# A change to a kernel

A Trainium2 kernel in raw Bass. Each change is traced through the code before it is run; then its result is given, and at the end why.

## The inputs

From the reference program:

~~~python
kernel_name = 'mk_xattn_ffn_d1_seqx_r4_3669d0'
~~~

The reference program's inputs, by name, type and shape:

~~~text
x: float32 [2, 512, 1024]
ctx_4096: float32 [2, 1024, 1024]
L0_xattn_x1_scale: float32 [1]
L0_xattn_x1_zp: float32 [1]
L0_xattn_x2_scale: float32 [1]
L0_xattn_x2_zp: float32 [1]
L0_ffn_W_base: float32 [1024, 1024]
L0_ffn_b_base: float32 [1024]
L0_ffn_W_router: float32 [8, 1024]
L0_ffn_A_stack: float32 [8, 16, 1024]
L0_ffn_B_stack: float32 [8, 1024, 16]
~~~

## The kernel

This version passes the check below. Parts that the changes do not touch are left out, as marked.

~~~python
from contextlib import ExitStack
import concourse.bass as bass
from concourse import mybir
P = 128
ALU = mybir.AluOpType
ACT = mybir.ActivationFunctionType
AX = mybir.AxisListType
F32 = mybir.dt.float32
F32R = mybir.dt.float32r
F16 = mybir.dt.float16
BF16 = mybir.dt.bfloat16
U8 = mybir.dt.uint8
I32 = mybir.dt.int32
U32 = mybir.dt.uint32
OFFSET = 1024.0
OFFSET_PAIR = 0x64006400
MIDDLE = 128.0
EPS = 1e-5
Y_SCALE = 1024.0
W_TOP = 16384.0
FLOOR = 1e-30
EXPONENT = 0x7F800000
RSQRT_SEED = float(0x5F3759DF)
SCALING = 2.0
def xattn_ffn(nc, x, ctx_kv, quant, w_t, bias, ar_t, b_t, out):
    B, S, D = x.shape
    T = B * S // P
    K = D // P
    ER = b_t.shape[0]
    EX = 8
    RANK = ER // EX
    AR = ar_t.shape[1] // K
    H = 512
# ... lines 34 to 39 stand in the diff
    x_tiles = x.rearrange("b (t p) d -> (b t) p d", p=P)
    out_tiles = out.rearrange("b (t p) d -> (b t) p d", p=P)
    ctx_tiles = ctx_kv.rearrange("b (k p) n -> (b k) p n", p=P)
    w_tiles = w_t.rearrange("(k p) n -> k p n", p=P)
    with ExitStack() as stack:
        def sb(name, shape, dt):
            return stack.enter_context(nc.sbuf_tensor(name, shape, dt))
        def sem(name):
            return stack.enter_context(nc.semaphore(name))
        xs = sb("xs", [P, T, D], F32)
        stage = sb("stage", [P, RING, D], F32)
        a2 = sb("a2", [P, N, D], F16)
        a1 = sb("a1", [P, T, D], F16)
        a1_t = sb("a1_t", [P, 4, K, P], F16)
        corr = sb("corr", [P, B, D], F32)
        bias_sb = sb("bias_sb", [P, D], F32)
        b_raw = sb("b_raw", [P, D], F32)
        w_hi = sb("w_hi", [P, K, D], F16)
        w_lo = sb("w_lo", [P, K, D], F16)
        ar_raw = sb("ar_raw", [P, K, AR], F32)
# ... lines 60 to 66 left out
        junk = sb("junk", [P, 2, D], BF16)
        hc = sb("hc", [P, ER], F32)
        hct_hi = sb("hct_hi", [P, P], F32R)
        hct_lo = sb("hct_lo", [P, P], F32R)
        ident = sb("ident", [P, P], F32)
        ident16 = sb("ident16", [P, P], F16)
        ones16 = sb("ones16", [P, 3 * P], F16)
        ones_b = sb("ones_b", [P, P], BF16)
        diag = sb("diag", [P, 3, P], BF16)
        expert_i = sb("expert_i", [P, EX], I32)
        expert = sb("expert", [P, EX], F32)
# ... lines 78 to 82 left out
        mvy = sb("mvy", [P, T, 2], F32)
        mvx = sb("mvx", [P, T, 2], F32)
        bnx = sb("bnx", [P, T, 2, 6], F32)
# ... lines 86 to 95 stand in the diff
        rowsum = sb("rowsum", [P, T], F32)
        row_term = sb("row_term", [P, T], F32)
        y_scale = sb("y_scale", [P, T], F32)
        y_bias = sb("y_bias", [P, T], F32)
# ... lines 100 to 104 left out
        c2 = sb("c2", [P, EX], F32)
        cw = sb("cw", [P, EX], F32)
        ps = stack.enter_context(nc.psum_tensor("ps", [P, 8, H], F32))
# ... lines 108 to 127 stand in the diff
        stage_in = [sem(f"stage_in{r}") for r in range(RING)]
        ar_in, b_in, bias_in = sem("ar_in"), sem("b_in"), sem("bias_in")
        stored = sem("stored")
        ident_ready, iota_ready, ident16_ready, ones_ready = (sem(n) for n in ("ident_ready", "iota_ready",
                                                                              "ident16_ready", "ones_ready"))
        a1_filled, a1_rest_filled, a2_first_filled, a2_filled = sem("a1_filled"), sem("a1_rest_filled"), sem("a2_first_filled"), sem("a2_filled")
        consts_ready = sem("consts_ready")
        vec_step = sem("vec_step")
        x_scaled, x_measured, x_quantised = (sem(n) for n in ("x_scaled", "x_measured", "x_quantised"))
# ... lines 137 to 148 stand in the diff
        y_scaled, y_ready, y_transposed = sem("y_scaled"), sem("y_ready"), sem("y_transposed")
        first_half_hi, first_half_lo = sem("first_half_hi"), sem("first_half_lo")
        yt_hi_ready, yt_lo_ready = sem("yt_hi_ready"), sem("yt_lo_ready")
        ar_done = sem("ar_done")
# ... lines 153 to 195 stand in the diff
            for i, (start, end) in enumerate(LAST_PIECES):
                sp.wait_ge(out_summed, T + i)
                sp.dma_start(out_tiles[T - 1][:, start:end], xs[:, T - 1, start:end]).then_inc(stored, 16)
            sp.wait_ge(stored, 16 * (T - 1 + len(LAST_PIECES)))
        @block.gpsimd
        def _(pool):
# ... lines 202 to 204 left out
            def then(ins):
                steps[0] += 1
                ins.then_inc(pool_step, 1)
                pool.wait_ge(pool_step, steps[0])
# ... lines 209 to 217 left out
            def scale_x(first, last):
                w = slice(first, last)
                pool.wait_ge(x_measured, last)
                inverse = inverse_roots(mvx, w)
                then(nc.gpsimd.tensor_scalar(q_scale[:, w], inverse, inv_s[:, 0:1], None, ALU.mult))
# ... lines 223 to 236 stand in the diff
                                    base=0, pattern=[[-1, P]], channel_multiplier=1).then_inc(ident_ready, 1)
            then(nc.gpsimd.memset(minus_half[:, :], -0.5))
            fill(a2[:, 4:8, :]).then_inc(a2_filled, 1)
            nc.gpsimd.iota(expert_i[:, :], pattern=[[1, EX]], base=0, channel_multiplier=0).then_inc(iota_ready, 1)
            fill(a1[:, 4:8, :]).then_inc(a1_rest_filled, 1)
            fill(a2[:, 8:16, :]).then_inc(a2_filled, 1)
# ... lines 243 to 253 stand in the diff
                if n < 4:
# ... lines 255 to 261 stand in the diff
                act.wait_ge(colsum_done, b + 1)
                nc.scalar.activation(corr[:, b, :].rearrange("p (h n) -> p h n", h=NH),
                                     ps[:, COLSUM_BANK:COLSUM_BANK + NH, :], ACT.Identity,
                                     bias=col_bias, scale=col_scale).then_inc(corr_ready, 1)
            def sum_row(t):
                act.wait_ge(x_quantised, t + 1)
                act.wait_ge(peaks_act, PEAKS)
                if t >= 2:
                    act.wait_ge(rows_summed, t - 1)
                nc.scalar.activation(junk[:, t % 2, :], a1[:, t, :], ACT.Copy, bias=-OFFSET - MIDDLE,
                                     accum_out=rowsum[:, t:t + 1]).then_inc(rows_summed, 1)
            def peaks_ar():
                act.wait_ge(ar_in, 16)
                nc.scalar.activation(junk[:, 0, :].rearrange("p (k c) -> p k c", k=K), ar_raw[:, :, 0:ER], ACT.Abs,
# ... lines 276 to 294 stand in the diff
                act.wait_ge(b_in, 16)
# ... lines 296 to 303 stand in the diff
                act.wait_ge(y_transposed, 1)
                for h, ready in ((0, first_half_hi), (1, yt_hi_ready)):
                    nc.scalar.activation(yt_hi[:, 0, h * K // 2:(h + 1) * K // 2, :].rearrange("p k c -> p (k c)"),
                                         ps[:, YT_BANKS.start + h, :], ACT.Copy).then_inc(ready, 1)
            def split_yt(t):
                act.wait_ge(y_transposed, t + 1)
                nc.scalar.activation(yt_hi[:, t % 2, :, :].rearrange("p (h k) c -> p h (k c)", h=2),
                                     ps[:, YT_BANKS, :], ACT.Copy).then_inc(yt_hi_ready, 1)
            def gate_weight(t):
                act.wait_ge(gate_diff, t + 1)
# ... lines 314 to 362 stand in the diff
        @block.vector
        def _(dve):
            steps = [0]
            def then(ins):
# ... lines 367 to 377 stand in the diff
            def statistics_x(t):
                dve.wait_ge(x0_half if t == 0 else x_in[t], 16)
                nc.vector.bn_stats(bnx[:, t, 0, :], xs[:, t, 0:H])
                dve.wait_ge(x_in[t], 16)
                then(nc.vector.bn_stats(bnx[:, t, 1, :], xs[:, t, H:D]))
                nc.vector.bn_aggr(mvx[:, t, :], bnx[:, t, :, :].rearrange("p a b -> p (a b)")).then_inc(x_measured, 1)
# ... lines 384 to 402 left out
            def quantise_x(t):
                if t == 4:
                    dve.wait_ge(a1_rest_filled, 1)
                dve.wait_ge(x_scaled, t + 1)
                nc.vector.tensor_scalar(low_bytes(a1[:, t, :]), xs[:, t, :], q_scale[:, t:t + 1],
                                        q_bias[:, t:t + 1], ALU.mult, ALU.add).then_inc(x_quantised, 1)
            def take_a1t(t):
                dve.wait_ge(a1_transposed, t + 1)
                if t >= 4:
                    dve.wait_ge(stage1_done, t - 3)
                nc.vector.tensor_scalar(a1_t[:, t % 4, :, :].rearrange("p k c -> p (k c)"),
                                        ps[:, a1_bank(t), :].bitcast(F16), minus_centre, None,
                                        ALU.add).then_inc(a1t_ready, 1)
            def sum_x1(t):
                dve.wait_ge(stage1_done, t + 1)
                dve.wait_ge(x_quantised, t + 1)
                nc.vector.scalar_tensor_tensor(
                    out=xs[:, t, :].rearrange("p (h n) -> p h n", h=NH),
# ... lines 421 to 465 stand in the diff
                                               in1=w_hi[:, k, :], op0=ALU.mult,
                                               op1=ALU.subtract).then_inc(w_lo_ready, 1)
            def split_b():
                dve.wait_ge(b_hi_ready, 1)
                nc.vector.tensor_tensor(b_lo[:, :], b_raw[:, :], b_hi[:, :].bitcast(F32),
                                        ALU.subtract).then_inc(b_lo_ready, 1)
            def split_first_yt():
                for h, hi_ready, lo_ready in ((0, first_half_hi, first_half_lo), (1, yt_hi_ready, yt_lo_ready)):
                    part = (slice(None), 0, slice(h * K // 2, (h + 1) * K // 2))
                    dve.wait_ge(hi_ready, 1)
                    nc.vector.tensor_tensor(yt_lo[part].rearrange("p k c -> p (k c)"), ps[:, YT_BANKS.start + h, :],
                                            yt_hi[part].rearrange("p k c -> p (k c)"),
                                            ALU.subtract).then_inc(lo_ready, 1)
            def split_yt(t):
                def halves(a):
                    return a.rearrange("p (h k) c -> p h (k c)", h=2)
                dve.wait_ge(yt_hi_ready, t + 1)
# ... lines 483 to 489 stand in the diff
                                        ALU.subtract).then_inc(gate_diff, 1)
                then(nc.vector.max_index(top_i[:, :], top[:, :], logits))
# ... lines 492 to 494 left out
                then(nc.vector.reciprocal(gate[:, 3:4], gate[:, 2:3]))
                nc.vector.tensor_scalar(c1[:, :], expert[:, :], top_f[:, 0:1], gate[:, 3:4], ALU.is_equal, ALU.mult)
                then(nc.vector.tensor_scalar(gate[:, 4:5], gate[:, 1:2], gate[:, 3:4], None, ALU.mult))
# ... lines 498 to 519 stand in the diff
                nc.vector.scalar_tensor_tensor(
                    out=xs[:, t, :].rearrange("p (h n) -> p h n", n=H),
                    in0=ps[:, OUT_BANK[t % 2]:OUT_BANK[t % 2] + NH, :], scalar=w_undo,
                    in1=xs[:, t, :].rearrange("p (h n) -> p h n", n=H),
# ... lines 524 to 531 stand in the diff
            nc.vector.reciprocal(inv_s[:, 0:1], prm[:, 0:1])
            nc.vector.reciprocal(inv_s[:, 2:3], prm[:, 2:3]).then_inc(consts_ready, 1)
# ... lines 534 to 540 left out
            nc.vector.tensor_scalar(row_shift, centre_1, MIDDLE, -float(D), ALU.subtract, ALU.mult)
            then(nc.vector.tensor_scalar(row_scale, z2c, s12, -1.0, ALU.mult, ALU.mult))
# ... lines 543 to 550 stand in the diff
            statistics_x(1)
            take_a1t(0)
            statistics_x(2)
# ... lines 554 to 616 stand in the diff
                dve.wait_ge(out_done, T + start // H)
                nc.vector.scalar_tensor_tensor(
                    out=xs[:, last, start:end],
                    in0=ps[:, OUT_BANK[1] + start // H, start % H:start % H + end - start],
                    scalar=w_undo, in1=xs[:, last, start:end],
# ... lines 622 to 631 stand in the diff
                last.then_inc(a1_transposed, 1)
            def column_sums(b, k):
                pe.wait_ge(ctx_ready, b * K + k + 1)
                for h in range(NH):
                    last = nc.tensor.matmul(ps[:, COLSUM_BANK + h, :], ones16[:, 0:P],
                                            a2[:, b * K + k, h * H:(h + 1) * H], start=k == 0, stop=k == K - 1)
                if k == K - 1:
                    last.then_inc(colsum_done, 1)
            def product(t, k):
                n = t // TB * K + k
                pe.wait_ge(ctx_ready, n + 1)
                for h in range(NH):
                    last = nc.tensor.matmul(ps[:, s1_bank(t) + h, :], a1_t[:, t % 4, k, :],
# ... lines 645 to 650 stand in the diff
                for k in range(K):
                    last = nc.tensor.transpose(ps[:, bank + k // 4, (k % 4) * P:(k % 4 + 1) * P],
                                               y[:, k * P:(k + 1) * P], ident[:, :])
# ... lines 654 to 662 stand in the diff
                    nc.tensor.matmul(dst, yt_hi[:, p, k, :], ar_lo[:, k, :], start=False, stop=False)
                    last = nc.tensor.matmul(dst, yt_lo[:, p, k, :], ar_hi[:, k, :], start=False, stop=k == K - 1)
                last.then_inc(ar_done, 1)
            def lora(t, halves=range(NH), stop=False):
                pe.wait_ge(hct_lo_ready, t + 1)
                for part, rhs in ((hct_hi, b_hi), (hct_hi, b_lo), (hct_lo, b_hi)):
                    for h in halves:
                        ins = nc.tensor.matmul(ps[:, OUT_BANK[t % 2] + h, :], part[:, :], rhs[:, h * H:(h + 1) * H],
# ... lines 671 to 748 stand in the diff
            last = T - 1
            pe.wait_ge(yt_lo_ready, T)
            narrow(last)
            pe.wait_ge(out_summed, last - 1)
# ... lines 753 to 758 left out
def kernel(x, ctx_4096, L0_xattn_x1_scale, L0_xattn_x1_zp, L0_xattn_x2_scale, L0_xattn_x2_zp,
# ... lines 760 to 763 left out
    D = x.shape[-1]
    experts, rank, _ = L0_ffn_A_stack.shape
# ... lines 766 to 783 left out
~~~

## The check

Each version is built for the chip and then run in the instruction-level simulator with its race detector on. The run must end, and the outputs must be finite and agree with the reference within bounds. A version can fail by a data race, a semaphore race, a deadlock, NaN or inf, wrong values, a read of memory that it has not written, or a refusal by the build. The simulator fills memory that was never written with NaN and refuses most reads of bytes that still belong to an earlier tile.

## Change 1, to the kernel above

~~~diff
--- before.py
+++ after.py
@@ -34,6 +34,7 @@
     NH = D // H
     N = B * K
     WARM_UP = 24
+    KEEP_WARM = (2, 5, 3)
     RING = 8
     TB = T // B
     assert ER == P and AR == ER + EX and NH == 2 and K == RING and T == 8 and B == 2
@@ -86,10 +87,11 @@
         rsx = sb("rsx", [P, 5, T], F32)
         minus_half = sb("minus_half", [P, T], F32)
         root = sb("root", [P, 3, T], F32)
-        peak = sb("peak", [P, 2 + K], F32)
+        peak = sb("peak", [P, 2 + K // 2], F32)
         top_w = sb("top_w", [P, 1], F32)
         power = sb("power", [P, 3], F32)
         scale = sb("scale", [P, 3], F32)
+        root_scale = sb("root_scale", [P, 3], F32)
         ar_undo = sb("ar_undo", [P, 1], F32)
         q_scale = sb("q_scale", [P, T], F32)
         q_bias = sb("q_bias", [P, T], F32)
@@ -108,20 +110,21 @@
         (s12, d1, z2c, col_scale, col_bias, row_scale, row_shift, centre_1, minus_centre, den_scale,
          w_undo, ratio) = (con[:, i:i + 1] for i in range(12))
         def s1_bank(t):
-            return 2 * (t % 2)
+            return 2 * (t % 2) if t < TB else 6
         def a1_bank(t):
-            return 4 + t % 2
+            return 4 + t % 2 if t < TB else 3
         def low_bytes(tile):
             return tile.bitcast(U8)[:, 0:2 * D:2]
+        def ar_cols(t, first, last):
+            return slice(2 * P * (t % 2) + first, 2 * P * (t % 2) + last)
         COLSUM_BANK = 6
-        PEAK_BANK = 6
-        PEAK_W_BANK = 4
+        WARM_BANK = 5
+        PEAK_BANK = 4
         YT_BANKS = slice(6, 8)
-        OUT_BANK = [0, 4]
+        OUT_BANK = [4, 0]
         AR_BANK = 2
-        HCT = slice(256, 256 + P)
         LAST_PIECES = ((0, H), (H, H + H // 2), (H + H // 2, D))
-        PEAKS = 2 + K
+        PEAKS = 2 + K // 2
         quant_in = sem("quant_in")
         x0_half = sem("x0_half")
         x_in = [sem(f"x_in{t}") for t in range(T)]
@@ -137,12 +140,11 @@
         a1_transposed, a1t_ready = sem("a1_transposed"), sem("a1t_ready")
         ctx_ready = sem("ctx_ready")
         stage1_done, x1_summed = sem("stage1_done"), sem("x1_summed")
-        colsum_done, corr_ready, x1_ready = sem("colsum_done"), sem("corr_ready"), sem("x1_ready")
+        colsum_done, corr_ready = sem("colsum_done"), sem("corr_ready")
+        x1_ready, x1_pool_ready = sem("x1_ready"), sem("x1_pool_ready")
         rows_summed = sem("rows_summed")
-        ar_diag_ready, ar_peaks_done = sem("ar_diag_ready"), sem("ar_peaks_done")
-        ar_scale_ready, ar_hi_ready, ar_lo_ready = sem("ar_scale_ready"), sem("ar_hi_ready"), sem("ar_lo_ready")
-        peaks_act = sem("peaks_act")
-        w_diag_ready, w_peaks_done, w_scale_ready = sem("w_diag_ready"), sem("w_peaks_done"), sem("w_scale_ready")
+        peaks_act, diag_ready, peaks_done = sem("peaks_act"), sem("diag_ready"), sem("peaks_done")
+        scale_ready, ar_hi_ready, ar_lo_ready = sem("scale_ready"), sem("ar_hi_ready"), sem("ar_lo_ready")
         w_hi_ready, w_lo_ready = sem("w_hi_ready"), sem("w_lo_ready")
         b_hi_ready, b_lo_ready = sem("b_hi_ready"), sem("b_lo_ready")
         y_measured, pool_step = sem("y_measured"), sem("pool_step")
@@ -153,43 +155,45 @@
         gate_diff, gate_exp, hc_ready = sem("gate_diff"), sem("gate_exp"), sem("hc_ready")
         hc_transposed, hct_hi_ready, hct_lo_ready = sem("hc_transposed"), sem("hct_hi_ready"), sem("hct_lo_ready")
         out_done, bias_added, out_summed = sem("out_done"), sem("bias_added"), sem("out_summed")
-        def staged(n):
-            return stage_in[n % RING], 16 * (n // RING + 1)
+        def ctx_staged(n):
+            return stage_in[n % RING], 16 if n < K else 48
+        def w_staged(k):
+            return stage_in[k], 32
         block = stack.enter_context(nc.Block())
         @block.sync
         def _(sp):
             def load_x(t):
                 sp.dma_start(xs[:, t, :], x_tiles[t]).then_inc(x_in[t], 16)
-            def load_staged(n):
-                if n >= RING:
-                    sp.wait_ge(ctx_ready, n - RING + 1)
-                src = ctx_tiles[n] if n < N else w_tiles[n - N]
-                sp.dma_start(stage[:, n % RING, :], src).then_inc(stage_in[n % RING], 16)
+            def load_ctx(n):
+                if n >= K:
+                    sp.wait_ge(w_lo_ready, n - K + 1)
+                sp.dma_start(stage[:, n % RING, :], ctx_tiles[n]).then_inc(stage_in[n % RING], 16)
+            def load_w(k):
+                sp.wait_ge(ctx_ready, k + 1)
+                sp.dma_start(stage[:, k, :], w_tiles[k]).then_inc(stage_in[k], 16)
             sp.dma_start(xs[:, 0, 0:H], x_tiles[0][:, 0:H]).then_inc(x0_half, 16)
             sp.dma_start(xs[:, 0, H:D], x_tiles[0][:, H:D]).then_inc(x_in[0], 16)
             for n in range(3):
-                load_staged(n)
+                load_ctx(n)
             load_x(1)
-            load_staged(3)
-            load_staged(4)
+            load_ctx(3)
+            load_ctx(4)
             load_x(2)
-            load_staged(5)
-            load_staged(6)
+            load_ctx(5)
+            load_ctx(6)
             load_x(3)
-            load_staged(7)
+            load_ctx(7)
+            sp.dma_start(ar_raw[:, :, :].rearrange("p k c -> p (k c)"), ar_t).then_inc(ar_in, 16)
+            for k in range(K):
+                load_w(k)
             load_x(4)
+            sp.dma_start(b_raw[:, :], b_t).then_inc(b_in, 16)
+            sp.dma_start(bias_sb[:, :], bias.partition_broadcast(P)).then_inc(bias_in, 16)
             load_x(5)
-            for n in range(8, 12):
-                load_staged(n)
             load_x(6)
             load_x(7)
-            for n in range(12, N):
-                load_staged(n)
-            sp.dma_start(ar_raw[:, :, :].rearrange("p k c -> p (k c)"), ar_t).then_inc(ar_in, 16)
-            for n in range(N, N + K):
-                load_staged(n)
-            sp.dma_start(b_raw[:, :], b_t).then_inc(b_in, 16)
-            sp.dma_start(bias_sb[:, :], bias.partition_broadcast(P)).then_inc(bias_in, 16)
+            for n in range(K, N):
+                load_ctx(n)
             for t in range(T - 1):
                 sp.wait_ge(out_summed, t + 1)
                 sp.dma_start(out_tiles[t], xs[:, t, :]).then_inc(stored, 16)
@@ -223,14 +227,32 @@
                 then(nc.gpsimd.tensor_tensor(root[:, 2, w], mvx[:, w, 0], q_scale[:, w], ALU.mult))
                 nc.gpsimd.tensor_scalar(q_bias[:, w], root[:, 2, w], -1.0, prm[:, 1:2], ALU.mult,
                                         ALU.add).then_inc(x_scaled, last - first)
-            def scale_y(first, last):
-                w = slice(first, last)
-                pool.wait_ge(y_measured, last)
+            def scale_y(t):
+                w = slice(t, t + 1)
+                pool.wait_ge(y_measured, t + 1)
                 inverse = inverse_roots(mvy, w)
                 then(nc.gpsimd.tensor_scalar(y_scale[:, w], inverse, Y_SCALE, None, ALU.mult))
                 then(nc.gpsimd.tensor_tensor(root[:, 2, w], mvy[:, w, 0], y_scale[:, w], ALU.mult))
-                nc.gpsimd.tensor_scalar(y_bias[:, w], root[:, 2, w], -1.0, None,
-                                        ALU.mult).then_inc(y_scaled, last - first)
+                nc.gpsimd.tensor_scalar(y_bias[:, w], root[:, 2, w], -1.0, None, ALU.mult).then_inc(y_scaled, 1)
+            def make_y(t):
+                pool.wait_ge(y_scaled, t + 1)
+                if t > 0:
+                    pool.wait_ge(y_transposed, t)
+                nc.gpsimd.tensor_scalar(y[:, :], xs[:, t, :], y_scale[:, t:t + 1], y_bias[:, t:t + 1], ALU.mult,
+                                        ALU.add).then_inc(y_ready, 1)
+            def add_corr(t):
+                pool.wait_ge(x1_summed, t + 1)
+                pool.wait_ge(corr_ready, t // TB + 1)
+                nc.gpsimd.tensor_tensor(xs[:, t, :], xs[:, t, :], corr[:, t // TB, :],
+                                        ALU.add).then_inc(x1_pool_ready, 1)
+            def add_bias(t):
+                pool.wait_ge(rows_summed, t + 1)
+                then(nc.gpsimd.tensor_scalar(row_term[:, t:t + 1], rowsum[:, t:t + 1], row_shift, row_scale,
+                                             ALU.add, ALU.mult))
+                pool.wait_ge(y_ready, t + 1)
+                pool.wait_ge(bias_in, 16)
+                nc.gpsimd.scalar_tensor_tensor(out=xs[:, t, :], in0=xs[:, t, :], scalar=row_term[:, t:t + 1],
+                                               in1=bias_sb[:, :], op0=ALU.add, op1=ALU.add).then_inc(bias_added, 1)
             nc.gpsimd.memset(ident[:, :], 0.0).then_inc(ident_ready, 1)
             pool.wait_ge(ident_ready, 1)
             nc.gpsimd.affine_select(out=ident[:, :], in_=ident[:, :], compare_op=ALU.not_equal, fill=1.0,
@@ -243,11 +265,25 @@
             pool.wait_ge(consts_ready, 1)
             scale_x(1, 2)
             scale_x(2, 4)
-            scale_x(4, 6)
-            scale_x(6, 8)
-            scale_y(0, 2)
+            scale_y(0)
+            make_y(0)
+            scale_y(1)
+            make_y(1)
+            add_corr(2)
+            add_corr(3)
+            scale_y(2)
+            add_bias(0)
+            scale_x(4, 5)
+            scale_y(3)
+            add_bias(1)
             for t in range(2, T):
-                scale_y(t, t + 1)
+                if 3 <= t < T - 1:
+                    scale_y(t + 1)
+                add_bias(t)
+                if t + 3 < T:
+                    scale_x(t + 3, t + 4)
+                if t + 2 < T:
+                    add_corr(t + 2)
         @block.scalar
         def _(act):
             def quantise_ctx(n):
@@ -255,7 +291,7 @@
                     act.wait_ge(a2_first_filled, n // 2 + 1)
                 elif n in (4, 8):
                     act.wait_ge(a2_filled, n // 4)
-                act.wait_ge(*staged(n))
+                act.wait_ge(*ctx_staged(n))
                 nc.scalar.activation(low_bytes(a2[:, n, :]), stage[:, n % RING, :], ACT.Identity,
                                      bias=prm[:, 3:4], scale=inv_s[:, 2:3]).then_inc(ctx_ready, 1)
             def make_corr(b):
@@ -276,19 +312,19 @@
                                      accum_out=peak[:, 0:1]).then_inc(peaks_act, 1)
                 nc.scalar.activation(junk[:, 1, 0:K * EX].rearrange("p (k c) -> p k c", k=K), ar_raw[:, :, ER:AR],
                                      ACT.Abs, accum_out=peak[:, 1:2]).then_inc(peaks_act, 1)
-            def peak_w(k):
-                act.wait_ge(*staged(N + k))
-                act.wait_ge(peaks_act, k + 1)
-                nc.scalar.activation(junk[:, k % 2, :], stage[:, k, :], ACT.Abs,
-                                     accum_out=peak[:, 2 + k:3 + k]).then_inc(peaks_act, 1)
+            def peak_of_two_w(i):
+                act.wait_ge(*w_staged(2 * i))
+                act.wait_ge(*w_staged(2 * i + 1))
+                act.wait_ge(peaks_act, i + 2)
+                nc.scalar.activation(junk[:, :, :], stage[:, 2 * i:2 * i + 2, :], ACT.Abs,
+                                     accum_out=peak[:, 2 + i:3 + i]).then_inc(peaks_act, 1)
             def split_ar():
-                act.wait_ge(ar_scale_ready, 1)
+                act.wait_ge(scale_ready, 1)
                 for cols, i in ((slice(0, ER), 0), (slice(ER, AR), 1)):
                     nc.scalar.activation(ar_hi[:, :, cols], ar_raw[:, :, cols], ACT.Identity,
                                          scale=scale[:, i:i + 1]).then_inc(ar_hi_ready, 1)
             def split_w(k):
-                act.wait_ge(*staged(N + k))
-                act.wait_ge(w_scale_ready, 1)
+                act.wait_ge(scale_ready, 1)
                 nc.scalar.activation(w_hi[:, k, :], stage[:, k, :], ACT.Identity,
                                      scale=scale[:, 2:3]).then_inc(w_hi_ready, 1)
             def split_b():
@@ -296,8 +332,7 @@
                 nc.scalar.activation(b_hi[:, :], b_raw[:, :], ACT.Copy).then_inc(b_hi_ready, 1)
             def make_y(t):
                 act.wait_ge(y_scaled, t + 1)
-                if t > 0:
-                    act.wait_ge(y_transposed, t)
+                act.wait_ge(y_transposed, t)
                 nc.scalar.activation(y[:, :], xs[:, t, :], ACT.Identity, bias=y_bias[:, t:t + 1],
                                      scale=y_scale[:, t:t + 1]).then_inc(y_ready, 1)
             def split_first_yt():
@@ -314,49 +349,43 @@
                 nc.scalar.activation(gate[:, 1:2], gate[:, 0:1], ACT.Exp, scale=ar_undo[:, 0:1]).then_inc(gate_exp, 1)
             def split_hct(t):
                 act.wait_ge(hc_transposed, t + 1)
-                nc.scalar.activation(hct_hi[:, :], ps[:, AR_BANK, HCT], ACT.Copy).then_inc(hct_hi_ready, 1)
+                nc.scalar.activation(hct_hi[:, :], ps[:, AR_BANK, ar_cols(t, 0, P)], ACT.Copy).then_inc(hct_hi_ready, 1)
             act.dma_start(prm[:, :], quant.partition_broadcast(P)).then_inc(quant_in, 16)
             act.wait_ge(ones_ready, 1)
             nc.scalar.activation(gate[:, 0:1], ones16[:, 0:1], ACT.Copy)
             act.wait_ge(quant_in, 16)
             act.wait_ge(consts_ready, 1)
-            for n in range(8):
+            for n in range(K):
                 quantise_ctx(n)
+            peaks_ar()
             act.wait_ge(consts_ready, 2)
             make_corr(0)
-            for n in range(8, N):
+            for i in range(K // 2):
+                peak_of_two_w(i)
+            split_first_yt()
+            for k in range(K):
+                split_w(k)
+            split_yt(1)
+            split_ar()
+            split_b()
+            for n in range(K, K + 6):
                 quantise_ctx(n)
-            peaks_ar()
-            for k in range(4):
-                peak_w(k)
+            gate_weight(0)
+            for n in range(K + 6, N):
+                quantise_ctx(n)
+            split_hct(0)
+            make_y(2)
+            gate_weight(1)
+            sum_row(0)
+            split_yt(2)
+            split_hct(1)
             make_corr(1)
-            peak_w(4)
-            make_y(0)
-            for k in range(5, K):
-                peak_w(k)
-            split_ar()
-            split_first_yt()
-            split_w(0)
-            split_w(1)
-            split_w(2)
-            make_y(1)
-            split_w(3)
-            split_w(4)
-            split_w(5)
-            gate_weight(0)
-            split_w(6)
-            split_w(7)
-            split_b()
-            split_yt(1)
-            split_hct(0)
-            sum_row(0)
             sum_row(1)
-            for t in range(1, T):
+            for t in range(2, T):
+                gate_weight(t)
                 if t + 1 < T:
                     make_y(t + 1)
-                gate_weight(t)
-                if t + 1 < T:
-                    sum_row(t + 1)
+                sum_row(t)
                 split_hct(t)
                 if t + 1 < T:
                     split_yt(t + 1)
@@ -367,11 +396,14 @@
                 steps[0] += 1
                 ins.then_inc(vec_step, 1)
                 dve.wait_ge(vec_step, steps[0])
+            def add_corr(t):
+                dve.wait_ge(x1_summed, t + 1)
+                dve.wait_ge(corr_ready, 1)
+                nc.vector.tensor_tensor(xs[:, t, :], xs[:, t, :], corr[:, 0, :], ALU.add).then_inc(x1_ready, 1)
+                dve.wait_ge(x1_ready, t + 1)
             def statistics_y(t):
-                dve.wait_ge(x1_summed, t + 1)
-                dve.wait_ge(corr_ready, t // TB + 1)
-                nc.vector.tensor_tensor(xs[:, t, :], xs[:, t, :], corr[:, t // TB, :], ALU.add).then_inc(x1_ready, 1)
-                dve.wait_ge(x1_ready, t + 1)
+                if t >= 2:
+                    dve.wait_ge(x1_pool_ready, t - 1)
                 nc.vector.bn_stats(bny[:, t, 0, :], xs[:, t, 0:H])
                 then(nc.vector.bn_stats(bny[:, t, 1, :], xs[:, t, H:D]))
                 nc.vector.bn_aggr(mvy[:, t, :], bny[:, t, :, :].rearrange("p a b -> p (a b)")).then_inc(y_measured, 1)
@@ -421,45 +453,30 @@
                     in0=ps[:, s1_bank(t):s1_bank(t) + 2, :], scalar=s12,
                     in1=xs[:, t, :].rearrange("p (h n) -> p h n", h=NH),
                     op0=ALU.mult, op1=ALU.add).then_inc(x1_summed, 1)
-            def spread(peaks, i):
-                return nc.vector.tensor_scalar(diag[:, i, :], ident16[:, :], peaks, None, ALU.mult)
-            def to_powers(first, last):
-                some = slice(first, last)
-                then(nc.vector.tensor_scalar(power[:, some], power[:, some], FLOOR, None, ALU.max))
-                then(nc.vector.tensor_scalar(power[:, some].bitcast(I32), power[:, some].bitcast(I32), EXPONENT, None,
+            def spread_peaks():
+                dve.wait_ge(peaks_act, PEAKS)
+                then(nc.vector.tensor_reduce(top_w[:, :], peak[:, 2:PEAKS], AX.X, ALU.max))
+                for i, peaks in enumerate((peak[:, 0:1], peak[:, 1:2], top_w[:, :])):
+                    nc.vector.tensor_scalar(diag[:, i, :], ident16[:, :], peaks, None, ALU.mult).then_inc(diag_ready, 1)
+            def make_scales():
+                dve.wait_ge(peaks_done, 1)
+                then(nc.vector.tensor_reduce(power[:, :], ps[:, PEAK_BANK, 0:3 * P].rearrange("p (g n) -> p g n", g=3),
+                                             AX.X, ALU.max))
+                then(nc.vector.tensor_scalar(power[:, :], power[:, :], FLOOR, None, ALU.max))
+                then(nc.vector.tensor_scalar(power[:, :].bitcast(I32), power[:, :].bitcast(I32), EXPONENT, None,
                                              ALU.bitwise_and))
-                then(nc.vector.reciprocal(scale[:, some], power[:, some]))
-            def peaks_ar():
-                dve.wait_ge(peaks_act, 2)
-                spread(peak[:, 0:1], 0)
-                spread(peak[:, 1:2], 1).then_inc(ar_diag_ready, 1)
-            def scale_ar():
-                dve.wait_ge(ar_peaks_done, 1)
-                then(nc.vector.tensor_reduce(power[:, 0:2], ps[:, PEAK_BANK, 0:2 * P].rearrange("p (g n) -> p g n", g=2),
-                                             AX.X, ALU.max))
-                to_powers(0, 2)
+                then(nc.vector.reciprocal(root_scale[:, :], power[:, :]))
+                nc.vector.tensor_scalar(scale[:, :], root_scale[:, :], W_TOP, None, ALU.mult).then_inc(scale_ready, 1)
                 nc.vector.tensor_scalar(ar_undo[:, :], power[:, 1:2], 1.0 / (W_TOP * Y_SCALE), None, ALU.mult)
-                then(nc.vector.tensor_scalar(ratio, scale[:, 0:1], 1.0 / SCALING, None, ALU.mult))
-                nc.vector.tensor_scalar(scale[:, 0:2], scale[:, 0:2], W_TOP, None, ALU.mult).then_inc(ar_scale_ready, 1)
-                dve.wait_ge(ar_scale_ready, 1)
+                then(nc.vector.tensor_scalar(ratio, root_scale[:, 0:1], 1.0 / SCALING, None, ALU.mult))
+                nc.vector.tensor_scalar(w_undo, power[:, 2:3], 1.0 / (W_TOP * Y_SCALE), None, ALU.mult)
+                then(nc.vector.tensor_scalar(den_scale, power[:, 2:3], ratio, None, ALU.mult))
             def split_ar():
                 dve.wait_ge(ar_hi_ready, 2)
                 for cols, i in ((slice(0, ER), 0), (slice(ER, AR), 1)):
                     nc.vector.scalar_tensor_tensor(out=ar_lo[:, :, cols], in0=ar_raw[:, :, cols],
                                                    scalar=scale[:, i:i + 1], in1=ar_hi[:, :, cols],
                                                    op0=ALU.mult, op1=ALU.subtract).then_inc(ar_lo_ready, 1)
-            def peaks_w():
-                dve.wait_ge(peaks_act, PEAKS)
-                then(nc.vector.tensor_reduce(top_w[:, :], peak[:, 2:2 + K], AX.X, ALU.max))
-                spread(top_w[:, :], 2).then_inc(w_diag_ready, 1)
-            def scale_w():
-                dve.wait_ge(w_peaks_done, 1)
-                then(nc.vector.tensor_reduce(power[:, 2:3], ps[:, PEAK_W_BANK, 0:P], AX.X, ALU.max))
-                to_powers(2, 3)
-                nc.vector.tensor_scalar(w_undo, power[:, 2:3], 1.0 / (W_TOP * Y_SCALE), None, ALU.mult)
-                nc.vector.tensor_scalar(den_scale, power[:, 2:3], ratio, None, ALU.mult)
-                nc.vector.tensor_scalar(scale[:, 2:3], scale[:, 2:3], W_TOP, None, ALU.mult).then_inc(w_scale_ready, 1)
-                dve.wait_ge(w_scale_ready, 1)
             def split_w(k):
                 dve.wait_ge(w_hi_ready, k + 1)
                 nc.vector.scalar_tensor_tensor(out=w_lo[:, k, :], in0=stage[:, k, :], scalar=scale[:, 2:3],
@@ -483,7 +500,7 @@
                 nc.vector.tensor_tensor(halves(yt_lo[:, t % 2, :, :]), ps[:, YT_BANKS, :],
                                         halves(yt_hi[:, t % 2, :, :]), ALU.subtract).then_inc(yt_lo_ready, 1)
             def gate_tile(t):
-                logits = ps[:, AR_BANK, ER:AR]
+                logits = ps[:, AR_BANK, ar_cols(t, ER, AR)]
                 dve.wait_ge(ar_done, t + 1)
                 then(nc.vector.max(top[:, :], logits))
                 nc.vector.tensor_scalar(gate[:, 0:1], top[:, 1:2], top[:, 0:1], None,
@@ -498,22 +515,16 @@
                 then(nc.vector.tensor_scalar(c2[:, :], expert[:, :], top_f[:, 1:2], gate[:, 4:5],
                                              ALU.is_equal, ALU.mult))
                 then(nc.vector.tensor_tensor(cw[:, :], c1[:, :], c2[:, :], ALU.add))
+                if t > 0:
+                    dve.wait_ge(hc_transposed, t)
                 nc.vector.tensor_tensor(hc[:, :].rearrange("p (e r) -> p e r", e=EX),
-                                        ps[:, AR_BANK, 0:ER].rearrange("p (e r) -> p e r", e=EX),
+                                        ps[:, AR_BANK, ar_cols(t, 0, ER)].rearrange("p (e r) -> p e r", e=EX),
                                         cw[:, :].unsqueeze(2).to_broadcast([P, EX, RANK]),
                                         ALU.mult).then_inc(hc_ready, 1)
             def split_hct(t):
                 dve.wait_ge(hct_hi_ready, t + 1)
-                nc.vector.tensor_tensor(hct_lo[:, :], ps[:, AR_BANK, HCT], hct_hi[:, :].bitcast(F32),
+                nc.vector.tensor_tensor(hct_lo[:, :], ps[:, AR_BANK, ar_cols(t, 0, P)], hct_hi[:, :].bitcast(F32),
                                         ALU.subtract).then_inc(hct_lo_ready, 1)
-            def add_bias(t):
-                dve.wait_ge(rows_summed, t + 1)
-                then(nc.vector.tensor_scalar(row_term[:, t:t + 1], rowsum[:, t:t + 1], row_shift, row_scale,
-                                             ALU.add, ALU.mult))
-                dve.wait_ge(y_ready, t + 1)
-                dve.wait_ge(bias_in, 16)
-                nc.vector.scalar_tensor_tensor(out=xs[:, t, :], in0=xs[:, t, :], scalar=row_term[:, t:t + 1],
-                                               in1=bias_sb[:, :], op0=ALU.add, op1=ALU.add).then_inc(bias_added, 1)
             def sum_out(t):
                 dve.wait_ge(out_done, t + 1)
                 dve.wait_ge(bias_added, t + 1)
@@ -524,8 +535,11 @@
                     op0=ALU.mult, op1=ALU.add).then_inc(out_summed, 1)
             nc.vector.memset(ones16[:, :], 1.0).then_inc(ones_ready, 1)
             nc.vector.memset(ones_b[:, :], 1.0).then_inc(ones_ready, 1)
-            for tile, first, filled in ((a2, 0, a2_first_filled), (a1, 0, a1_filled), (a2, 2, a2_first_filled),
-                                        (a1, 2, a1_filled)):
+            nc.vector.memset(a2[:, 0:2, :].rearrange("p t d -> p (t d)").bitcast(U32),
+                             OFFSET_PAIR).then_inc(a2_first_filled, 1)
+            dve.wait_ge(ident_ready, 2)
+            nc.vector.tensor_copy(ident16[:, :], ident[:, :]).then_inc(ident16_ready, 1)
+            for tile, first, filled in ((a1, 0, a1_filled), (a2, 2, a2_first_filled), (a1, 2, a1_filled)):
                 nc.vector.memset(tile[:, first:first + 2, :].rearrange("p t d -> p (t d)").bitcast(U32),
                                  OFFSET_PAIR).then_inc(filled, 1)
             dve.wait_ge(quant_in, 16)
@@ -543,8 +557,6 @@
             then(nc.vector.tensor_scalar(col_scale, d1, s12, None, ALU.mult))
             nc.vector.tensor_scalar(col_bias, col_scale, z2c, -float(D), ALU.mult, ALU.mult).then_inc(consts_ready, 1)
             dve.wait_ge(a1_filled, 2)
-            dve.wait_ge(ident_ready, 2)
-            nc.vector.tensor_copy(ident16[:, :], ident[:, :]).then_inc(ident16_ready, 1)
             statistics_x(0)
             scale_first_x()
             quantise_x(0)
@@ -554,63 +566,56 @@
             quantise_x(1)
             statistics_x(3)
             take_a1t(1)
+            dve.wait_ge(iota_ready, 1)
+            nc.vector.tensor_copy(expert[:, :], expert_i[:, :])
             sum_x1(0)
             quantise_x(2)
             take_a1t(2)
+            add_corr(0)
+            statistics_y(0)
             quantise_x(3)
-            statistics_x(4)
-            statistics_x(5)
             sum_x1(1)
             take_a1t(3)
+            sum_x1(2)
+            spread_peaks()
+            make_scales()
+            split_first_yt()
+            add_corr(1)
+            statistics_y(1)
+            sum_x1(3)
+            for k in range(4):
+                split_w(k)
+            split_yt(1)
+            split_ar()
+            for k in range(4, K):
+                split_w(k)
+            statistics_y(2)
+            gate_tile(0)
+            split_b()
+            statistics_x(4)
+            split_hct(0)
+            statistics_y(3)
+            gate_tile(1)
             quantise_x(4)
-            quantise_x(5)
-            sum_x1(2)
-            take_a1t(4)
-            statistics_x(6)
-            statistics_x(7)
-            sum_x1(3)
-            statistics_y(0)
-            statistics_y(1)
-            quantise_x(6)
-            quantise_x(7)
-            take_a1t(5)
-            peaks_ar()
-            sum_x1(4)
-            take_a1t(6)
-            scale_ar()
-            sum_x1(5)
-            peaks_w()
-            scale_w()
-            take_a1t(7)
-            sum_x1(6)
-            split_first_yt()
-            split_w(0)
-            split_w(1)
-            sum_x1(7)
-            split_w(2)
-            split_ar()
-            split_w(3)
-            split_w(4)
-            dve.wait_ge(iota_ready, 1)
-            then(nc.vector.tensor_copy(expert[:, :], expert_i[:, :]))
-            gate_tile(0)
-            split_w(5)
-            statistics_y(2)
-            split_w(6)
-            split_w(7)
-            split_b()
-            split_yt(1)
-            split_hct(0)
-            add_bias(0)
-            for t in range(1, T):
+            split_yt(2)
+            split_hct(1)
+            sum_out(0)
+            for t in range(2, T):
                 gate_tile(t)
+                if t + 2 < T:
+                    take_a1t(t + 2)
                 sum_out(t - 1)
+                if t + 3 < T:
+                    statistics_x(t + 3)
+                if t + 2 < T:
+                    sum_x1(t + 2)
                 split_hct(t)
-                add_bias(t)
+                if t + 3 < T:
+                    quantise_x(t + 3)
+                if t + 1 < T:
+                    split_yt(t + 1)
                 if t + 2 < T:
                     statistics_y(t + 2)
-                if t + 1 < T:
-                    split_yt(t + 1)
             last = T - 1
             dve.wait_ge(bias_added, T)
             for start, end in LAST_PIECES:
@@ -622,10 +627,15 @@
                     op0=ALU.mult, op1=ALU.add).then_inc(out_summed, 1)
         @block.tensor
         def _(pe):
+            def keep_warm(n):
+                for _ in range(n):
+                    nc.tensor.matmul(ps[:, WARM_BANK, 0:3 * P], ones16[:, 0:P], ones16[:, :], start=True, stop=True)
             def transpose_a1(t):
                 pe.wait_ge(x_quantised, t + 1)
-                if t >= 2:
-                    pe.wait_ge(a1t_ready, t - 1)
+                if t == TB:
+                    pe.wait_ge(x1_summed, TB)
+                elif t >= 2:
+                    pe.wait_ge(a1t_ready, t - 1 if t < TB else t)
                 bank = ps[:, a1_bank(t), :].bitcast(F16)
                 for k in range(K):
                     last = nc.tensor.transpose(bank[:, k * P:(k + 1) * P], a1[:, t, k * P:(k + 1) * P], ident16[:, :])
@@ -645,6 +655,11 @@
                                             a2[:, n, h * H:(h + 1) * H], start=k == 0, stop=k == K - 1)
                 if k == K - 1:
                     last.then_inc(stage1_done, 1)
+            def late_product(t):
+                pe.wait_ge(a1t_ready, t + 1)
+                pe.wait_ge(corr_ready, 2)
+                for k in range(K):
+                    product(t, k)
             def transpose_y(t):
                 pe.wait_ge(y_ready, t + 1)
                 bank = YT_BANKS.start
@@ -654,9 +669,9 @@
                 last.then_inc(y_transposed, 1)
             def transpose_hc(t):
                 pe.wait_ge(hc_ready, t + 1)
-                nc.tensor.transpose(ps[:, AR_BANK, HCT], hc[:, :], ident[:, :]).then_inc(hc_transposed, 1)
+                nc.tensor.transpose(ps[:, AR_BANK, ar_cols(t, 0, P)], hc[:, :], ident[:, :]).then_inc(hc_transposed, 1)
             def narrow(t):
-                dst = ps[:, AR_BANK, 0:AR]
+                dst = ps[:, AR_BANK, ar_cols(t, 0, AR)]
                 p = t % 2
                 for k in range(K):
                     nc.tensor.matmul(dst, yt_hi[:, p, k, :], ar_hi[:, k, :], start=k == 0, stop=False)
@@ -671,78 +686,91 @@
                                                start=False, stop=stop and part is hct_lo)
                 if stop:
                     ins.then_inc(out_done, 1)
-            def wide(t, k, stop, halves=range(NH)):
+            def wide(t, k, stop, halves=range(NH), parts=(0, 1, 2)):
                 p = t % 2
                 hi, lo = yt_hi[:, p, k, :], yt_lo[:, p, k, :]
-                for part, rhs in ((hi, w_hi), (hi, w_lo), (lo, w_hi)):
+                every = ((hi, w_hi), (hi, w_lo), (lo, w_hi))
+                for i in parts:
+                    part, rhs = every[i]
                     for h in halves:
                         ins = nc.tensor.matmul(ps[:, OUT_BANK[p] + h, :], part, rhs[:, k, h * H:(h + 1) * H],
-                                               start=k == 0 and part is hi and rhs is w_hi, stop=stop and part is lo)
+                                               start=k == 0 and i == 0, stop=stop and i == 2)
                 if stop:
                     ins.then_inc(out_done, 1)
             pe.wait_ge(ones_ready, 2)
             for _ in range(WARM_UP):
                 nc.tensor.matmul(ps[:, COLSUM_BANK, 0:3 * P], ones16[:, 0:P], ones16[:, :], start=True, stop=True)
             column_sums(0, 0)
+            keep_warm(KEEP_WARM[0])
             column_sums(0, 1)
+            keep_warm(KEEP_WARM[1])
             pe.wait_ge(ident16_ready, 1)
             transpose_a1(0)
             column_sums(0, 2)
-            for t in range(T):
+            keep_warm(KEEP_WARM[2])
+            for t in range(TB):
                 pe.wait_ge(a1t_ready, t + 1)
                 if t >= 2:
                     pe.wait_ge(x1_summed, t - 1)
                 for k in range(K):
-                    if t == T - 2 and k == 6:
-                        pe.wait_ge(w_diag_ready, 1)
-                        nc.tensor.matmul(ps[:, PEAK_W_BANK, 0:P], ones_b[:, :], diag[:, 2, :],
-                                         start=True, stop=True).then_inc(w_peaks_done, 1)
+                    if t == TB - 1 and k == 3:
+                        pe.wait_ge(diag_ready, 3)
+                        nc.tensor.matmul(ps[:, PEAK_BANK, 0:3 * P], ones_b[:, :],
+                                         diag[:, :, :].rearrange("p g n -> p (g n)"),
+                                         start=True, stop=True).then_inc(peaks_done, 1)
                     product(t, k)
                     if t == 0 and k >= 3:
                         column_sums(0, k)
-                    if t == TB:
-                        if k == 0:
-                            pe.wait_ge(corr_ready, 1)
-                        column_sums(1, k)
-                    if t == TB + 1 and k == 6:
-                        pe.wait_ge(corr_ready, 2)
-                        pe.wait_ge(ar_diag_ready, 1)
-                        nc.tensor.matmul(ps[:, PEAK_BANK, 0:2 * P], ones_b[:, :],
-                                         diag[:, 0:2, :].rearrange("p g n -> p (g n)"),
-                                         start=True, stop=True).then_inc(ar_peaks_done, 1)
-                    if t == T - 2 and k == 2:
-                        pe.wait_ge(ar_scale_ready, 1)
+                    if t + 1 < TB and k == 4:
+                        transpose_a1(t + 1)
+                    if t == TB - 1 and k == 4:
                         transpose_y(0)
-                    if t + 1 < T and k == (6 if t == 0 else 4):
-                        transpose_a1(t + 1)
-            pe.wait_ge(x1_summed, T - 1)
-            pe.wait_ge(first_half_lo, 1)
             for k in range(K):
+                pe.wait_ge(w_hi_ready, k + 1)
+                if k == 0:
+                    pe.wait_ge(first_half_lo, 1)
                 if k == K // 2:
                     pe.wait_ge(yt_lo_ready, 1)
+                wide(0, k, False, parts=(0, 2))
+            transpose_y(1)
+            pe.wait_ge(x1_summed, TB)
+            pe.wait_ge(yt_lo_ready, 2)
+            for k in range(K):
+                wide(1, k, False, parts=(0, 2))
+            pe.wait_ge(ar_lo_ready, 2)
+            narrow(0)
+            for k in range(K):
                 pe.wait_ge(w_lo_ready, k + 1)
-                wide(0, k, False)
-                if k == 3:
-                    pe.wait_ge(x1_summed, T)
-                    pe.wait_ge(yt_lo_ready, 1)
-                    pe.wait_ge(ar_lo_ready, 2)
-                    narrow(0)
+                wide(0, k, False, parts=(1,))
+            narrow(1)
+            transpose_hc(0)
+            for k in range(K):
+                wide(1, k, False, parts=(1,))
                 if k == 4:
-                    transpose_y(1)
+                    pe.wait_ge(b_lo_ready, 1)
+                    lora(0, stop=True)
                 if k == 6:
-                    transpose_hc(0)
-            pe.wait_ge(b_lo_ready, 1)
-            lora(0, stop=True)
-            for t in range(1, T - 1):
+                    transpose_y(2)
+            transpose_hc(1)
+            pe.wait_ge(yt_lo_ready, 3)
+            for k in range(K):
+                column_sums(1, k)
+            lora(1, stop=True)
+            for t in range(2, T - 1):
                 pe.wait_ge(yt_lo_ready, t + 1)
                 narrow(t)
-                if t >= 2:
-                    pe.wait_ge(out_summed, t - 1)
+                pe.wait_ge(out_summed, t - 1)
                 for k in range(K):
                     wide(t, k, k == K - 1)
-                    if k == 2:
+                    if k == 0 and t + 2 < T:
+                        transpose_a1(t + 2)
+                    if k == 2 and t + 2 < T:
+                        late_product(t + 2)
+                    if k == 3:
                         transpose_hc(t)
-                    if k == 3:
+                    if k == 4:
+                        if t + 2 < T:
+                            pe.wait_ge(x1_summed, t + 3)
                         transpose_y(t + 1)
                     if k == 5:
                         lora(t)
~~~

### Trace

1. Hunks in diff order.
 - Constants: `KEEP_WARM`; `peak` and `PEAKS` shrink to 2+K//2 = 6; `root_scale` is added.
 - Banks: `s1_bank` is 0/2 for t<4, then 6; `a1_bank` is 4/5, then 3. `ar_cols` gives columns 0.. for even t and 256.. for odd t, all in `AR_BANK` 2. `WARM_BANK` 5, `PEAK_BANK` 4, `OUT_BANK` [4, 0].
 - Semaphores: `x1_pool_ready` is added; the ar and w peak/scale semaphores are merged.
 - SP: w tiles are loaded into `stage` between the two context halves.
 - Pool: gains `make_y`, `add_corr`, `add_bias`.
 - Act: `peak_of_two_w`, new order.
 - DVE: `add_corr`, `spread_peaks`, `make_scales`, an `hc` guard, new order.
 - PE: `keep_warm`, `late_product`, `wide(parts)`, new order.

2. Stage ring. Slot 0 takes ctx 0 (semaphore 16), w 0 after `ctx_ready` 1 (32), and ctx 8 after `w_lo_ready` 1 (48). Does `split_w` on Act lack a load wait? `peak_of_two_w` waited for 32 on all eight slots earlier on that queue. DVE's `split_w(k)` follows `w_hi_ready` k+1, so `w_lo_ready` covers both readers. Slot 7 is the same with ctx 15 and `w_lo_ready` 8. Closed.

3. Peaks. `peaks_ar` gives 2 and four pair calls give 6 = `PEAKS`. Call i writes both `junk` halves after `peaks_act` i+2, so its predecessor has finished. The sum now spans 2048 elements; it remains an upper bound on the largest element, so the scale can fall by a power of two, which fp16 hi/lo halves absorb. `ratio` is read after its `then`, and `den_scale` has one as well. Closed.

4. First half on PE. `transpose_a1(1)` needs `x_quantised` 2. t=2 needs `x1_summed` 1; t=3 needs 2 and `a1t_ready` 4. At t=3, k=3, `diag_ready` 3 comes from `spread_peaks`, queued behind `sum_x1(2)`, which of PE's semaphores needs only `stage1_done` 3. No cycle. The peak matmul overwrites bank 4 after `a1t_ready` 4, so `take_a1t(2)` has read it. `keep_warm` writes bank 5 before `transpose_a1(1)`, with no reader.

5. `transpose_y(0)` writes banks 6 and 7, whose column sums are read by `make_corr(0)`. `y_ready` 1 follows `y_measured` 1, which follows `corr_ready` 1. Closed. `wide(0)` starts banks 4, 5 after `w_hi_ready` 1, hence after `scale_ready` and the peak reduction. `wide(1)` takes banks 0, 1 after `x1_summed` 4. Closed.

6. Does the Pool order form a cycle? `make_y(1)` needs `y_transposed` 1 and `y_measured` 2. `add_corr(2)`, `add_corr(3)` need `x1_summed` 3 and 4. `add_bias(0)` needs `rows_summed` 1, from Act after `make_y(2)` and `gate_weight(1)`. `make_y(2)` needs `y_scaled` 3, queued on Pool before `add_bias(0)`; `gate_weight(1)` needs `gate_diff` 2, whose DVE work precedes `quantise_x(4)`. `quantise_x(4)` needs `scale_x(4, 5)`, right after `add_bias(0)`. No cycle. `y_ready` has two writers, but Act's first increment waits for `y_transposed` 2, after both Pool increments.

7. Middle trip t=3: PE waits `out_summed` 2, `transpose_a1(5)` needs `x_quantised` 6 and `a1t_ready` 5, both supplied in trip 2. `late_product(5)` reuses 6, 7 after `yt_lo_ready` 4; `transpose_y(4)` waits `x1_summed` 6. `statistics_y(5)` waits `x1_pool_ready` 4, Pool's `add_corr(5)`. Trip t=5 reaches `x1_summed` 8; trip t=6 skips late work. Closed. The final `wide` calls are left out.

8. SBUF reuse. `split_yt(2)` overwrites `yt_hi` slot 0 after `y_transposed` 3, behind every `wide(0)`; matmuls complete in program order, as the Trainium skill's TensorE page states. `split_hct(1)` overwrites `hct_hi` after `hc_transposed` 2, behind `lora(0)`. `hc` has its new guard. Closed.

9. Bank 2. `narrow(0)` writes columns 0–135 and raises `ar_done` 1. PE then runs `wide(0, k, False, parts=(1,))` with `w_lo_ready` k+1, and then `narrow(1)` writes columns 256–391 of the same bank. What orders `narrow(1)` against `gate_tile(0)`, whose `logits` and `hc` operands are VectorE reads of bank 2? Of PE's semaphores, `gate_tile(0)` waits only for `ar_done` 1. Before `narrow(1)`, PE has waited for `yt_lo_ready` 2, `ar_lo_ready` 2 and `w_lo_ready` 8. DVE queues all of those before `gate_tile(0)`: `split_w(7)`, `statistics_y(2)`, `gate_tile(0)`. The wait `hc_ready` 1 stands in `transpose_hc(0)`, after `narrow(1)`. Nothing orders the pair either way.

10. Can they meet in time? After `w_lo_ready` 8, PE has two 512-column matmuls and then 24 matmuls of 136 columns. DVE has two 512-element `bn_stats` and an aggregate, then several dependent reads of bank 2, the last of which also waits on Act's exponential. The two spans are of like length and likely overlap. The columns are disjoint, so no byte is shared and `narrow(1)`'s first matmul clears only bits of a finished group; the numbers would survive an address-only view. The Trainium skill's PSUM page, however, says a TensorE write and a VectorE read in one bank and quadrant collide even at disjoint columns, raising an error and spoiling reads. All 128 partitions are used, so the quadrants coincide.

11. Other bank 2 pairs: `transpose_hc(0)` follows `hc_ready` 1, and `gate_tile(1)` stands behind DVE's `split_hct(0)`, hence behind that transpose. `narrow(2)` follows `lora(1)`, which waits `hct_lo_ready` 2. From there each `narrow` follows the previous `lora`. Only `narrow(1)` against `gate_tile(0)` is open.

12. Queues, stage ring and the other buffers hold together, and no deadlock appears. The one fault is the unordered PE write and DVE read of bank 2, a PSUM bank conflict whose meeting depends on timing but is likely. If the check sees only byte overlap, the version would pass. The forecast is a data race through the bank conflict, with moderate confidence.

Verdict before the run: it fails with a data race (chance of passing: 42 in 100).

### Result

The version was refused by the build.

~~~text
ValueError: I-245: Engine Pool is invalid for TensorScalarPtr instruction. Must be DVE. A scalar_tensor_tensor runs only on the Vector engine (DVE), and the compiler refuses the program. Use nc.vector.scalar_tensor_tensor
  line 809, in kernel: xattn_ffn(nc, **args)
  line 204, in xattn_ffn: @block.gpsimd
  line 275, in _: add_bias(0)
  line 254, in add_bias: nc.gpsimd.scalar_tensor_tensor(out=xs[:, t, :], in0=xs[:, t, :], scalar=row_term[:, t:t + 1],
~~~

## Trying a fix

The message refuses `nc.gpsimd.scalar_tensor_tensor`, built as a TensorScalarPtr instruction on Pool; it runs only on DVE. Its lines are 275, the call `add_bias(0)`, and 254, the instruction; 204 is the block and 809 the kernel call. Change 1 moved `add_bias` from DVE to Pool and kept the instruction. In the Pool queue `make_y(0)` was built before `add_bias(0)`, so Pool's `tensor_scalar` with pointer scalars is accepted, as is `tensor_tensor` in `add_corr`. The repair has to give `xs + row_term + bias_sb` in such instructions, the second waiting for the first. Returning `add_bias` to DVE would undo the move. No other printed Pool line uses this instruction; the remaining ones are all on `nc.vector`.

~~~diff
--- before.py
+++ after.py
@@ -252,6 +252,6 @@
                 pool.wait_ge(y_ready, t + 1)
                 pool.wait_ge(bias_in, 16)
-                nc.gpsimd.scalar_tensor_tensor(out=xs[:, t, :], in0=xs[:, t, :], scalar=row_term[:, t:t + 1],
-                                               in1=bias_sb[:, :], op0=ALU.add, op1=ALU.add).then_inc(bias_added, 1)
+                then(nc.gpsimd.tensor_scalar(xs[:, t, :], xs[:, t, :], row_term[:, t:t + 1], None, ALU.add))
+                nc.gpsimd.tensor_tensor(xs[:, t, :], xs[:, t, :], bias_sb[:, :], ALU.add).then_inc(bias_added, 1)
             nc.gpsimd.memset(ident[:, :], 0.0).then_inc(ident_ready, 1)
             pool.wait_ge(ident_ready, 1)
~~~

Both instructions have forms that Pool already built. `then` orders the in-place pair and keeps its own count of `pool_step`; `bias_added` still rises once per tile, after the final write, and the order of additions is unchanged. No new wait on another engine appears, so no cycle is added. The refusal hid the Act, DVE and PE programs, which were not yet built, and the unordered bank 2 pair of steps 9 and 10, which may now be reported. That is the main doubt. Chance of passing: 62 in 100.

The patched version failed with a data race.

~~~text
PsumBankConflict: PSUM bank conflict (core 0): DVE READ(ps) and the earlier PE WRITE(ps) both use PSUM bank 2, partitions 0-31, and nothing orders them: the earlier instruction is PE instruction #270 and engine DVE is only synchronized with PE instructions through #251. Two engines may not access one 2048-byte PSUM bank within the same 32-partition quadrant at the same time, reads included and whether or not their bytes overlap (here partitions 0-127 on PE and 0-127 on DVE): the bank is one single-ported RAM per partition and the hardware does not arbitrate. On trn2 the NEFF runs to completion and NRT reports TRAINIUM_NC_ERROR_TYPE_PSUM_COLLISION (NRT_EXEC_COMPLETED_WITH_ERR, code 1004), a colliding read can return corrupted data and a colliding Activation or DVE write is mostly dropped; measured for every pairing of a PE write, an Activation read or write and a DVE read or write in one block, clean across quadrants and across banks. Order the two with a semaphore wait, or put them on different banks. (neuron-cc's scheduler fences such pairs, in a pass concourse does not run; Tile se
~~~

### A second try, on top of the first

The refusal is gone, so the first patch did its work; a fault that it hid now shows, the one step 9 left open. The message, cut at its end, gives PE write #270 in bank 2 and a DVE read synchronized only through #251. Counting PE matmuls and transposes from 1, `narrow(0)` ends at 251, where it raises `ar_done` 1. The 16 matmuls of `wide(0, k, False, parts=(1,))` end at 267, so #270 is the third of `narrow(1)`. Of PE's semaphores, `gate_tile(0)` waits only for `ar_done` 1. Change 1 put `narrow(1)` before `transpose_hc(0)`, hence before `hc_ready` 1. PE needs that wait before `narrow(1)`: `hc` is the last bank 2 read of `gate_tile(0)`. Other bank 2 pairs are ordered as in step 11.

~~~diff
--- before.py
+++ after.py
@@ -743,4 +743,5 @@
                 pe.wait_ge(w_lo_ready, k + 1)
                 wide(0, k, False, parts=(1,))
+            pe.wait_ge(hc_ready, 1)
             narrow(1)
             transpose_hc(0)
~~~

The wait puts every bank 2 read of `gate_tile(0)` before `narrow(1)`; `transpose_hc(0)` already waits for the same count. It closes no cycle: `gate_tile(0)` needs `ar_done` 1, Act's `gate_weight(0)` behind six context tiles released by `w_lo_ready` up to 6, and `statistics_y(2)` behind Pool's `add_corr(2)`, none of which waits for `narrow(1)`. Recounting the uses of banks 0 to 7 showed no second open pair, but left-out lines and later instructions could hold another fault. Chance of passing: 82 in 100.

The patched version passed the check.

The run confirms both patches together; neither was run alone in a passing version, and the patched version was not run on a chip. The new wait cures the bank conflict, and the two Pool instructions cure the refusal. Given up are the overlap of `narrow(1)` with `gate_tile(0)` and one fused pass over `xs`. Placing `transpose_hc(0)` ahead of `narrow(1)` would supply the same wait, but it would open another pair: both `split_hct(0)` calls, on Act and on DVE, read bank 2 after that transpose, and nothing would order `narrow(1)` against them.

## Why change 1 failed

The rule that decides the refusal comes from the message: a `scalar_tensor_tensor` runs only on the Vector engine. No wait or value is involved. Before the change the same arithmetic stood as `nc.vector.scalar_tensor_tensor`, which the build accepts.

The second fault falls under the rule on the Trainium skill's PSUM page: a TensorE write and a VectorE read in one bank and quadrant must be ordered, even at disjoint columns.

On a chip. The build refuses this version, so no program exists and nothing reaches a chip.

The trace in hindsight. Step 6 missed the fault, though its finding of no cycle is not what failed. It followed `add_bias` on Pool only through its waits and did not ask whether Pool may execute `nc.gpsimd.scalar_tensor_tensor`. The printed diff showed the move: the `nc.vector` form is removed and the `nc.gpsimd` form added. The other arithmetic calls printed in the Pool block are `tensor_scalar` or `tensor_tensor`, which gave no precedent for it.

Step 12 called the bank 2 conflict the one fault and said that the version would pass if the check saw only byte overlap. Both are false, because the build refuses the version before it can be simulated. Its forecast of a data race as the result of this version was wrong for the same reason. The conflict itself, found in steps 9 and 10, was real: once the refusal was mended, the check reported it although the columns are disjoint. The patched version orders the pair with one wait and passes.

To carry over. When a change moves an operation to another engine's block, check first that the engine may execute that instruction, before tracing semaphores. A `scalar_tensor_tensor` moved from `nc.vector` to `nc.gpsimd` is refused at build.
